# A change to a kernel

A Trainium2 kernel in raw Bass. Each change is traced through the code before it is run; then its result is given, and at the end why.

## The inputs

From the reference program:

~~~python
kernel_name = 'mk_decoder_postln_d2_seqx_r4_847a3f'
~~~

The reference program's inputs, by name, type and shape:

~~~text
x: float32 [16, 128, 512]
ctx_512: float32 [16, 128, 128]
L0_attn_wq: float32 [512, 512]
L0_attn_bq: float32 [512]
L0_attn_wk: float32 [128, 512]
L0_attn_bk: float32 [128]
L0_attn_wv: float32 [128, 512]
L0_attn_bv: float32 [128]
L0_attn_wo: float32 [512, 512]
L0_attn_bo: float32 [512]
L0_xattn_Wq: float32 [2048, 512]
L0_xattn_w_kc_q: float32 [16, 128, 384]
L0_xattn_w_kc_kv: float32 [16, 128, 128]
L0_xattn_W_qr: float32 [16, 384, 64]
L0_xattn_W_kr: float32 [16, 128, 64]
L0_xattn_Wo: float32 [512, 2048]
L0_ffn_w1: float32 [1408, 512]
L0_ffn_w2: float32 [1408, 512]
L0_ffn_w3: float32 [512, 1408]
L1_attn_Wqkv: float32 [512, 1536]
L1_attn_bqkv: float32 [1536]
L1_attn_Wout: float32 [512, 512]
L1_attn_bout: float32 [512]
L1_attn_slopes: float32 [16]
L1_xattn_Wq: float32 [512, 512]
L1_xattn_Wkv_expand: float32 [1024, 128]
L1_xattn_Wout: float32 [512, 512]
L1_ffn_gate_weight: float32 [8, 512]
L1_ffn_gate_up_weights: float32 [8, 704, 512]
L1_ffn_down_weights: float32 [8, 512, 352]
L1_ffn_shared_gate_up: float32 [1408, 512]
L1_ffn_shared_down: float32 [512, 704]
~~~

## The kernel

This version passes the check below. Parts that the changes do not touch are left out, as marked.

~~~python
import concourse.bass as bass
from concourse import mybir
from contextlib import ExitStack
F32 = mybir.dt.float32
F32R = mybir.dt.float32r
U32 = mybir.dt.uint32
ALU = mybir.AluOpType
ACT = mybir.ActivationFunctionType
AX = mybir.AxisListType.X
P = 128
B = 16
DM = 512
C = DM // P
GT = 4
G = B // GT
N = GT * P
H = 16
D = DM // H
KV = 4
XH = 16
XR = 64
# ... lines 22 to 24 left out
E = 8
# ... lines 26 to 35 left out
class Stats:
    def __init__(self, sb, i):
        self.six, self.mv = sb(f"six{i}", [P, 6]), sb(f"mv{i}", [P, 2])
        self.ve, self.rs, self.spare = sb(f"ve{i}", [P, 1]), sb(f"rs{i}", [P, 1]), sb(f"spare{i}", [P, 2])
class Transposer:
    def __init__(self, S, xth, xtl, sem, bank_of):
        self.S, self.xth, self.xtl, self.bank_of = S, xth, xtl, bank_of
        self.full, self.hi, self.lo = sem("xt_full"), sem("xt_hi"), sem("xt_lo")
    def on_pe(self, pe, t):
        S = self.S
# ... lines 46 to 51 left out
    def on_dve(self, dve, t):
        dve.wait_ge(self.hi, t + 1)
        cols = slice(t * P, (t + 1) * P)
        dve.tensor_tensor(self.xtl[:, :, cols], four(self.S.bank[self.bank_of(t)]), f32(self.xth[:, :, cols]),
                          ALU.subtract).then_inc(self.lo, 1)
class Chain:
    def __init__(self, eng, sem):
        self.eng, self.sem, self.base, self.k = eng, sem, 0, 0
    def mark(self, ins):
        ins.then_inc(self.sem, 1)
        self.k += 1
        return self.base + self.k
    def link(self, ins):
        self.eng.wait_ge(self.sem, self.mark(ins))
    def wait(self, value):
        self.eng.wait_ge(self.sem, value)
    def turn(self, start, g, per):
        self.base, self.k = start + g * per, 0
def products(pe, out, wh, wl, xh, xl, first, last, **kw):
    pe.matmul(out, wh, xh, start=first, stop=False, **kw)
    pe.matmul(out, wh, xl, start=False, stop=False, **kw)
    return pe.matmul(out, wl, xh, start=False, stop=last, **kw)
class Ahead:
    def __init__(self, ctx, nc):
        words = DM + 3 * P + 3 * XR + P + DM
        sb = lambda n, shape, dt=F32: ctx.enter_context(nc.sbuf_tensor(f"ahead_{n}", shape, dt))
        self.krh, self.krl = sb("krh", [P, XH * XR], F32R), sb("krl", [P, XH * XR], F32R)
        self.kv = sb("kv", [P, B, P])
# ... lines 80 to 85 stand in the diff
        self.xgh, self.xgl = sb("xgh", [P, C, N], F32R), sb("xgl", [P, C, N], F32R)
        self.wqh, self.wql = sb("wqh", [P, C, DM], F32R), sb("wql", [P, C, DM], F32R)
        self.decay_kv = [sb(n, [P, C, DM], F32R) for n in ("wkh", "wkl", "wvh", "wvl")]
        first, second, third, fourth = self.decay_kv
        self.causal_kv = [first[:, i:i + 1, :] for i in range(C)]
        self.causal_o = (second, fourth)
        self.cgh, self.cgl = third[:, 0, :], third[:, 1, :]
        self.qt, self.kt = sb("qt", [P, 2, C, N]), sb("kt", [P, 2, C, N])
        self.v = sb("v", [P, 2, GT, H * D])
class Phase:
    def __init__(self, nc, name):
        self.nc, self.name, self.ctx, self.sems = nc, name, ExitStack(), []
    def __enter__(self):
        return self
    def sb(self, name, shape, dt=F32):
        return self.ctx.enter_context(self.nc.sbuf_tensor(f"{self.name}_{name}", shape, dt))
    def sem(self, name):
        self.sems.append(self.ctx.enter_context(self.nc.semaphore(f"{self.name}_{name}")))
        return self.sems[-1]
# ... lines 105 to 132 left out
def norm_stats(dve, ch, row, st, S):
    dve.tensor_copy(st.spare[:, 0:1], S.mhalf[:, :])
    ch.link(dve.bn_stats(out=st.six[:, :], in_=row))
    dve.tensor_copy(st.spare[:, 1:2], S.mhalf[:, :])
    ch.link(dve.bn_aggr(out=st.mv[:, :], in_=st.six[:, :]))
    return dve.tensor_scalar(st.ve[:, :], st.mv[:, 1:2], EPS, None, ALU.add)
def attention_phase(nc, S, kind, w):
    nk = 1 if kind == "gqa" else C
    kc = 1 if kind == "causal" else C
    vw = (KV if kind == "gqa" else H) * D
    soft = kind != "decay"
    bias = kind != "causal"
    scale = D ** -0.5
    NPP = 2 if soft else 4
    with Phase(nc, kind) as phase:
        sb, sem = phase.sb, phase.sem
        if kind == "gqa":
# ... lines 150 to 155 left out
        else:
            xgh, xgl, wqh, wql = S.pair.xgh, S.pair.xgl, S.pair.wqh, S.pair.wql
            qt, kt, v = S.pair.qt, S.pair.kt, S.pair.v
            wkh, wkl, wvh, wvl = S.pair.decay_kv if kind == "decay" else S.pair.causal_kv
        if kind == "causal":
            woh, wol = S.pair.causal_o
        else:
            woh, wol = sb("woh", [P, C, DM], F32R), sb("wol", [P, C, DM], F32R)
# ... lines 164 to 169 stand in the diff
            sums, rec = sb("sums", [P, 2, H]), sb("rec", [P, 2, H])
            spread = sb("spread", [P, DM])
            rts, on = sb("rts", [P, DM]), sb("on", [P, 2, DM])
            maskr, identr = sb("maskr", [P, P], F32R), sb("identr", [P, P], F32R)
        if kind == "causal":
            cs = sb("cs", [P, B, P])
        if kind != "gqa":
            cgh, cgl = S.pair.cgh, S.pair.cgl
            nkh, nkl, nvh, nvl = S.pair.causal_kv
        if bias:
            bqk = sb("bqk", [P, 8])
            bvr = sb("bvr", [P, 1 if kind == "gqa" else vw])
            bor = sb("bor", [P, DM])
        if kind == "gqa":
# ... lines 184 to 187 left out
        if kind == "decay":
# ... lines 189 to 203 left out
        x_in = [sem(f"x_in{g}") for g in range(G)]
# ... lines 205 to 208 left out
        pp_full, pp_hi, free_d, free_a = sem("pp_full"), sem("pp_hi"), sem("free_d"), sem("free_a")
# ... lines 210 to 212 left out
        ve_done, rs_done, dve_chain, act_chain = sem("ve_done"), sem("rs_done"), sem("dve_chain"), sem("act_chain")
# ... lines 214 to 278 left out
        dve_frees = {e: k + 1 for k, e in enumerate(by_dve)}
# ... lines 280 to 283 left out
        def wait_freed(eng, e):
            if e in act_frees:
                eng.wait_ge(free_a, act_frees[e])
            else:
                eng.wait_ge(free_d, dve_frees[e])
# ... lines 289 to 303 left out
        def _(sp):
# ... lines 305 to 309 left out
            for p, (src, hi, lo) in enumerate(pieces):
# ... lines 311 to 320 left out
                if kind == "gqa" and p >= 1:
                    sp.dma_start(S.X[:, p * GT:(p + 1) * GT, :], S.x_dram[:, p * GT:(p + 1) * GT, :]).then_inc(x_in[p], 16)
# ... lines 323 to 327 left out
            if kind == "gqa":
# ... lines 329 to 334 left out
            if kind == "decay":
                sp.wait_ge(zero_set, 1)
                with sp.Fori(0, SLOTS // P) as i:
                    for slots in (S.x_slots, S.y_slots):
                        rows = slots.rearrange("(i p) n -> i p n", p=P)[bass.ds(i, 1)].rearrange("o p n -> (o p) n")
                        sp.dma_start(rows, zeros[:, :]).then_inc(slots_zero, 16)
# ... lines 341 to 343 left out
                sp.wait_ge(pp_full, place[("v", G - 1, GT - 1)] + 1)
                sp.wait_ge(s_full, 2 * (B - GT))
                sp.dma_start(next_q, S.cross["q"].rearrange("p c n -> p (c n)")).then_inc(next_q_in, 16)
                for i, n in enumerate("kv"):
                    sp.dma_start(next_kv[:, i, :], S.cross[n].rearrange("p c n -> p (c n)")).then_inc(next_kv_in, 16)
        @block.gpsimd
# ... lines 350 to 355 stand in the diff
                pool.wait_ge(pp_full, place[("x", b, h)] + 1)
# ... lines 357 to 362 stand in the diff
                if what == "x" and bias and k > plan.index(("S", 0, 0)):
                    bias_row(b, h)
                elif what == "rec":
                    pool.wait_ge(rec_done, b + 1)
                    if b >= 1:
# ... lines 368 to 374 stand in the diff
        @block.scalar
        def _(act):
            ac = Chain(act, act_chain)
            if kind == "gqa":
# ... lines 379 to 382 left out
            def split(p):
                src, hi, lo = pieces[p]
                n = src.shape[1] * src.shape[2]
                if kind == "gqa" and p == 1:
# ... lines 387 to 391 left out
            def split_q():
                for c in range(C):
                    if kind == "gqa":
# ... lines 395 to 399 left out
            def constants():
                if soft:
# ... lines 402 to 404 left out
                    act.activation(maskr[:, :], (S.tril if kind == "gqa" else S.causal)[:, :], ACT.Copy).then_inc(const_hi, 1)
# ... lines 406 to 480 left out
        def _(dve):
            ch = Chain(dve, dve_chain)
            def split(p):
# ... lines 484 to 491 left out
                dve.tensor_tensor(flat(lo), whole, f32(flat(hi)), ALU.subtract).then_inc(ws_lo, 1)
            def constants():
                if kind == "decay":
                    dve.wait_ge(const_hi, 1)
                    upper16 = S.upper[:, :].unsqueeze(1).broadcast_to((P, H, P))
                    ch.link(dve.tensor_tensor(dec[:, :, :], dec[:, :, :], upper16, ALU.mult))
            def normalize(b):
                s = st[b % 2]
                row = S.X[:, b, :]
                dve.wait_ge(rs_done, b + 1)
                dve.tensor_scalar(row, row, s.mv[:, 0:1], s.rs[:, 0:1], ALU.subtract, ALU.mult).then_inc(x_normed, 1)
            def split_q():
                for c in range(C):
                    dve.wait_ge(wq_hi, c + 1)
                    if kind == "gqa":
# ... lines 507 to 510 left out
                    dve.tensor_tensor(wql[:, c, :], whole, f32(wqh[:, c, :]), ALU.subtract).then_inc(wq_lo, 1)
                if n_loads:
                    dve.wait_ge(const_in, 16 * n_loads)
            def biases():
                ch.link(dve.tensor_tensor(bt[:, :], bqk[:, :], brp[:, 0, :], ALU.mult))
                ch.link(dve.tensor_tensor(bsw[:, :], bsw[:, :], brp[:, 1, :], ALU.mult))
                ch.link(dve.tensor_tensor(bqk[:, :], bsw[:, :], bt[:, :], ALU.add))
# ... lines 518 to 523 stand in the diff
                        dve.tensor_tensor(wql[:, c, :], next_q[:, c * DM:(c + 1) * DM], f32(wqh[:, c, :]),
                                          ALU.subtract).then_inc(next_q_lo, 1)
                elif what == "nwkv":
                    for i, (hi, lo) in enumerate(((nkh, nkl), (nvh, nvl))):
                        dve.wait_ge(next_kv_hi, i + 1)
                        dve.tensor_tensor(lo[:, 0, :], next_kv[:, i, :], f32(hi[:, 0, :]), ALU.subtract).then_inc(next_kv_lo, 1)
                elif what == "wo":
                    dve.wait_ge(ws_hi, 1)
                    dve.tensor_tensor(flat(wol), ws[1], f32(flat(woh)), ALU.subtract).then_inc(ws_lo, 1)
                elif what in "qkv" and b == 0 and h == 0:
                    if what == "q":
                        split_q()
                        if kind == "gqa":
                            biases()
                    split("qkv".index(what) + 1)
                    if what == "v":
                        constants()
                if e in dve_frees:
                    if what == "out" and b:
                        normalize(b - 1)
                    dve.wait_ge(pp_full, place[e] + 1)
                bank = bank_of(e) if e in place else None
                if what == "nq":
                    dve.tensor_scalar(qt[:, 0, h, :], bank, scale, None, ALU.mult).then_inc(free_d, 1)
                elif what == "nk":
                    dve.tensor_copy(kt[:, 0, h, :], bank).then_inc(free_d, 1)
                elif what == "nv":
                    dve.tensor_copy(v[:, 0, h, :], bank).then_inc(free_d, 1)
                elif what in ("x", "c", "nx", "nc"):
# ... lines 553 to 555 left out
                    dve.tensor_tensor(lo, four(bank), f32(hi), ALU.subtract).then_inc(free_d, 1)
                elif what == "q":
# ... lines 558 to 564 left out
                    a.then_inc(free_d, 1)
                elif what == "k" and e in dve_frees:
# ... lines 567 to 571 left out
                    a.then_inc(free_d, 1)
                elif what == "v" and kind == "gqa" and h == 0:
                    dve.tensor_scalar(vt[:, :], bank, bvr[:, 0:1], None, ALU.add).then_inc(free_d, 1)
                elif what == "v" and kind == "gqa":
                    dve.tensor_copy(v[:, b % 2, :, :], four(bank)).then_inc(free_d, 1)
                elif what == "v":
# ... lines 578 to 582 left out
                    a.then_inc(free_d, 1)
# ... lines 584 to 586 left out
                elif what == "S":
                    dve.wait_ge(s_full, u + 1)
                    dve.tensor_tensor(pt[:, b % 2, 8 * h:8 * h + 8, :], unit_banks(h), dec[:, 8 * h:8 * h + 8, :],
                                      ALU.mult).then_inc(pt_done, 1)
                elif what == "kr":
                    dve.wait_ge(kr_hi, 1)
                    dve.tensor_tensor(S.ahead.krl[:, :], S.ahead.kr, f32(S.ahead.krh[:, :]), ALU.subtract).then_inc(kr_lo, 1)
                elif what == "T":
                    dve.wait_ge(pt_full, u + 1)
                    if kind == "gqa" and u == 2:
# ... lines 597 to 601 left out
                elif what == "pv" and soft:
                    dve.wait_ge(free_a, act_frees[("rt", b, 0)])
                    dve.tensor_tensor(on[:, b % 2, :], bank, rts[:, :], ALU.mult).then_inc(free_d, 1)
                elif what == "pv":
                    dve.wait_ge(pp_hi, hi_of[e])
                    dve.tensor_tensor(otl[:, b % 2, :], bank, f32(oth[:, b % 2, :]), ALU.subtract).then_inc(free_d, 1)
                elif what == "lo":
                    dve.wait_ge(oth_done, b + 1)
                    dve.tensor_tensor(otl[:, b % 2, :], on[:, b % 2, :], f32(oth[:, b % 2, :]),
                                      ALU.subtract).then_inc(otl_done, 1)
                elif what == "out":
                    row = S.X[:, b, :]
# ... lines 614 to 622 stand in the diff
                pe.wait_ge(turn_in, 16)
                for c in range(C):
# ... lines 625 to 635 left out
            if kind == "gqa":
                pe.wait_ge(S.ident_in, 16)
            for e in plan:
# ... lines 639 to 645 left out
                if what == "nx":
                    pe.wait_ge(x_normed, h + 1)
                    for c in range(C):
                        m = pe.transpose(bank[:, c * P:(c + 1) * P], S.X[:, h, c * P:(c + 1) * P], S.ident[:, :])
# ... lines 650 to 668 left out
                elif what == "x":
                    if kind == "gqa" and b == 0:
# ... lines 671 to 676 stand in the diff
                    if b == 1:
                        pe.wait_ge(x_in[0], 16)
                    for t in range(GT):
                        m = pe.transpose(bank[:, t * P:(t + 1) * P], cs[:, GT * b + t, :], S.ident[:, :])
                elif what in ("q", "k"):
                    if kind == "gqa" and e == ("q", 0, 0):
                        turn_weights()
                    if h == 0:
                        wait_freed(pe, ("c", b, 0) if what == "k" and kind == "causal" else ("x", b, GT - 1))
# ... lines 686 to 688 left out
                    src = [(cgh[:, :], cgl[:, :])] if what == "k" and kind == "causal" else \
                        [(xgh[:, c, :], xgl[:, c, :]) for c in range(C)]
                    for c, (xh, xl) in enumerate(src):
# ... lines 692 to 694 left out
                elif what == "v" and kind == "gqa":
# ... lines 696 to 711 left out
                elif what == "S":
# ... lines 713 to 723 left out
                    for j in range(4):
                        for x in range(2):
                            r = 2 * h + x
                            rows = slice(D * r, D * r + D)
# ... lines 728 to 746 left out
                elif what == "pv":
                    pe.wait_ge(pt_done, 2 * b + 2)
                    if not (kind == "causal" and b < GT):
                        wait_freed(pe, ("v", b // GT, 1 if kind == "gqa" else b % GT))
# ... lines 751 to 757 left out
                elif what == "out":
# ... lines 759 to 762 left out
                    if b == 0:
                        pe.wait_ge(ws_lo, 1 if kind == "causal" else 3)
# ... lines 765 to 771 left out
def latent_phase(nc, S, w):
    T = XH // 2
    GB = 2
    NG = B // GB
    NT = GB * P
    CB = DM + 3 * P + 3 * XR + P + DM
    with Phase(nc, "latent") as phase:
        sb, sem = phase.sb, phase.sem
        ahead2 = S.ahead.fold
        vl, vh = sb("vl", [P, XH, DM], F32R), sb("vh", [P, XH, DM], F32R)
        ch_, cl_ = sb("ch", [P, C, XH * XR], F32R), sb("cl", [P, C, XH * XR], F32R)
# ... lines 783 to 786 left out
        qt, kt = sb("qt", [P, 2, T, NT]), sb("kt", [P, 2, T, NT])
        pr, pt = sb("pr", [P, 8, P]), sb("pt", [P, 8, P])
        cth, ctl = sb("cth", [P, 2, N], F32R), sb("ctl", [P, 2, N], F32R)
# ... lines 790 to 795 stand in the diff
        last_use = [max((g for g in range(h) if staged[g] == staged[h]), default=None) for h in range(XH)]
        t1, t2 = pt[:, 0:4, :], pt[:, 4:8, :]
        turned = {("fv", 0, 0): [(0, 2)], ("q", 0, 0): [(2, 6)], ("q", 0, 1): [(6, 10), (10, 14)], ("fv", 9, 0): [(14, 16)]}
        turns = [rows for part in turned.values() for rows in part]
        kvr_in, kv_rot = sem("kvr_in"), sem("kv_rot")
        fold_in = S.fold_in + [sem(f"fold_in{i}") for i in range(2, 4)]
        pp_full, pp_hi, free_d, free_a = sem("pp_full"), sem("pp_hi"), sem("free_d"), sem("free_a")
        s_full, max_done, exp_done, p_norm = sem("s_full"), sem("max_done"), sem("exp_done"), sem("p_norm")
        pt_full, pt_done, out_done, y_free = sem("pt_full"), sem("pt_done"), sem("out_done"), sem("y_free")
        ct_full, ct_hi, ct_lo = sem("ct_full"), sem("ct_hi"), sem("ct_lo")
        ve_done, rs_done, dve_chain = sem("ve_done"), sem("rs_done"), sem("dve_chain")
# ... lines 807 to 810 left out
        units = [(0, 0), (1, 0), (0, 1), (1, 1)] + [(b, s) for b in range(GB, B) for s in range(2)]
        turn = {u: k for k, u in enumerate(units)}
        first = heads(0)[1:] + folds(0) + heads(0)[:1] + folds(1) + ks(0, 0, 1, 2, 3) + folds(2, 3) + qs(0, 0) + folds(4, 5, 6, 7) + qs(0, 1)
# ... lines 814 to 867 left out
        dve_frees = {e: k + 1 for k, e in enumerate(e for e in banked if e[0] != "fm")}
# ... lines 869 to 871 left out
        def wait_freed(eng, e):
            if e in act_frees:
                eng.wait_ge(free_a, act_frees[e])
            else:
                eng.wait_ge(free_d, dve_frees[e])
# ... lines 877 to 902 left out
        def wait_half_free(eng, e):
            what, b, i = e
            if what == "x" and i == 0 and b:
                eng.wait_ge(pp_full, place[("q", b - 1, 3)] + 1)
            if what == "c" and b:
                eng.wait_ge(pp_full, place[("k", b - 1, 3)] + 1)
# ... lines 909 to 911 left out
        def _(sp):
            for h in range(2, XH):
                if last_use[h] is not None:
                    sp.wait_ge(pp_full, place[("fc", last_use[h], 0)] + 1)
# ... lines 916 to 922 stand in the diff
        @block.scalar
        def _(act):
            act.dma_start(kvr[:, :, :], S.kv_rope).then_inc(kvr_in, 16)
            for e in plan:
# ... lines 927 to 940 left out
                elif what in ("E0", "E1"):
                    u = turn[(b, i)]
# ... lines 943 to 960 left out
        def _(dve):
            ch = Chain(dve, dve_chain)
            def rotate(lo, hi):
                n = hi - lo
                rows, a1, a2 = kv[:, lo:hi, :], t1[:, 0:n, :], t2[:, 0:n, :]
                for s in range(2):
                    to, fro = (slice(k * (P // 2), (k + 1) * (P // 2)) for k in (s, 1 - s))
                    sn = kvr[:, 1, to].unsqueeze(1).broadcast_to((P, n, P // 2))
                    a = dve.tensor_tensor(a1[:, :, to], rows[:, :, fro], sn, ALU.mult)
                ch.link(a)
                ch.link(dve.tensor_tensor(a2, rows, kvr[:, 0, :].unsqueeze(1).broadcast_to((P, n, P)), ALU.mult))
                dve.tensor_tensor(rows, a1, a2, ALU.add).then_inc(kv_rot, 1)
            def normalize(k, b):
                s = st[k % 2]
                row = S.X[:, b, :]
                dve.wait_ge(rs_done, k + 1)
# ... lines 977 to 982 stand in the diff
                        dve.wait_ge(kvr_in, 16)
# ... lines 984 to 989 stand in the diff
                    hi, lo = half_dst(*e)
                    dve.tensor_tensor(lo, half_src(what, S.bank[bank_no[e]]), f32(hi), ALU.subtract).then_inc(free_d, 1)
                elif e in ct_of:
# ... lines 993 to 996 left out
                    dve.tensor_tensor(ctl[:, x, :], S.bank[2 + x], f32(cth[:, x, :]), ALU.subtract).then_inc(ct_lo, 1)
                elif what in ("q", "k"):
                    dst = (qt if what == "q" else kt)[:, b % 2, 2 * i:2 * i + 2, :]
                    dve.wait_ge(pp_full, place[e] + 1)
                    dve.tensor_copy(dst, S.bank[bank_no[e]].rearrange("p (t n) -> p t n", n=NT)).then_inc(free_d, 1)
                elif what == "S":
                    dve.wait_ge(s_full, turn[(b, i)] + 1)
                    dve.tensor_reduce(nb[:, :], pair(0), AX, ALU.max, negate=True).then_inc(max_done, 1)
                elif what == "N":
                    dve.wait_ge(exp_done, turn[(b, i)] + 1)
                    ch.link(dve.reciprocal(rec[:, :], sums[:, :]))
                    dve.tensor_tensor(pr[:, :, :], pr[:, :, :], rec[:, :].unsqueeze(2).broadcast_to((P, 8, P)),
                                      ALU.mult).then_inc(p_norm, 1)
                elif what == "y":
                    k = ys[b] - 1
                    row = S.X[:, b, :]
                    if k:
# ... lines 1014 to 1022 stand in the diff
                what, b, i = e
                if e in place:
                    bank = S.bank[bank_no[e]]
                    if ahead[e] is not None:
                        wait_freed(pe, ahead[e])
                if what == "c":
                    pe.wait_ge(kv_rot, 1 if b == 0 else len(turns))
# ... lines 1030 to 1035 stand in the diff
                    wq, kcq, wqr, kckv, wo = folded(staged[b])
                    pe.wait_ge(fold_in[staged[b]], 16 * rounds[b])
                    for c in range(3):
# ... lines 1039 to 1064 left out
                elif what == "S":
# ... lines 1066 to 1071 left out
                    wait_freed(pe, ("q", b // GB, 2 * i + 1))
                    wait_freed(pe, ("k", b // GB, 2 * i + 1))
                    tok = slice((b % GB) * P, (b % GB + 1) * P)
                    for j in range(4):
                        for x in range(2):
                            rows = slice(XR * x, XR * (x + 1))
# ... lines 1078 to 1091 left out
                elif what in ("ct0", "ct1"):
                    x = int(what == "ct1")
                    pe.wait_ge(pt_done, turn[(b, i)] + 1)
                    pe.matmul(S.bank[2 + x], kv[:, b, :], pt[:, 4 * x:4 * x + 4, :].rearrange("p j t -> p (j t)"),
                              start=True, stop=True).then_inc(ct_full, 1)
                elif what in ("out0", "out1"):
                    x = int(what == "out1")
                    pe.wait_ge(ct_lo, 2 * turn[(b, i)] + x + 1)
                    if b < GB:
                        wait_freed(pe, ("fv", 8 * i + 7, 0))
                    elif i == 0 and x == 0:
                        pe.wait_ge(y_free, ys[b - 2])
# ... lines 1104 to 1112 left out
def ternary_ffn_phase(nc, S, w):
    J = NF0
    with Phase(nc, "ternary") as phase:
        sb, sem = phase.sb, phase.sem
# ... lines 1117 to 1120 left out
        below = sb("below", [P, 3, DM])
        tot, thr = sb("tot", [P, 3]), sb("thr", [P, 3, 2])
# ... lines 1123 to 1128 stand in the diff
        below_done, quant = sem("below_done"), sem("quant")
        gate_full, up_full, sig_done = sem("gate_full"), sem("up_full"), sem("sig_done")
        hf_done, hh_done, hl_done = sem("hf_done"), sem("hh_done"), sem("hl_done")
        down_done, y_free = sem("down_done"), sem("y_free")
        ve_done, rs_done, dve_chain = sem("ve_done"), sem("rs_done"), sem("dve_chain")
# ... lines 1134 to 1137 left out
        def over_tokens(eng, body):
            body(0, True)
            with eng.Fori(1, G) as g:
# ... lines 1141 to 1147 left out
        @block.gpsimd
        def _(pool):
# ... lines 1150 to 1161 stand in the diff
                                       op=ALU.pow).then_inc(rs_done, 1)
        @block.scalar
        def _(act):
            for t in range(GT):
                xt.on_act(act, t)
            def body(g, first):
                for j in range(J + 1):
                    if j < J:
# ... lines 1170 to 1173 left out
                        if first:
# ... lines 1175 to 1183 left out
        def _(dve):
            ch = Chain(dve, dve_chain)
# ... lines 1186 to 1188 left out
            for m in range(3):
                for s in range(2):
                    sign = 0.5 if s == 0 else -0.5
                    dve.tensor_scalar(thr[:, m, s:s + 1], yb[0][:, m:m + 1], sign / (F0 * DM), sign * 1e-8,
                                      ALU.mult, ALU.add).then_inc(thr_done, 1)
            dve.wait_ge(thr_done, 6)
            def compare(j):
                for m in range(3):
                    dve.wait_ge(below_done, 3 * j + m + 1)
                    dve.scalar_tensor_tensor(out=wq[:, j, m, :], in0=raw[:, j % RB, m, :], scalar=thr[:, m, 0:1],
                                             in1=below[:, m, :], op0=ALU.is_gt, op1=ALU.subtract).then_inc(quant, 1)
# ... lines 1200 to 1202 left out
            def stats(g, i):
                norm_stats(dve, ch, S.X[:, g * GT + i, :], st[i], S).then_inc(ve_done, 1)
            def normalize(g, i):
                row = S.X[:, g * GT + i, :]
                dve.wait_ge(rs_done, g * GT + (i + 1))
                dve.tensor_scalar(row, row, st[i].mv[:, 0:1], st[i].rs[:, 0:1], ALU.subtract, ALU.mult)
            def body(g, first):
                if not first:
                    ch.turn(0, g - 1, 2 * GT)
                for j in range(J + 1):
                    if first and j < J:
# ... lines 1214 to 1217 left out
                    if j < J:
# ... lines 1219 to 1222 left out
                        dve.tensor_tensor(hf[:, j % 2, :], sg[:, j % 2, :], up[j % 2][:, :], ALU.mult).then_inc(hf_done, 1)
                    if j >= 1:
# ... lines 1225 to 1230 stand in the diff
                        stats(g - 1, j - 1)
                    if not first and GT < j <= 2 * GT:
                        normalize(g - 1, j - GT - 1)
                for i in range(GT):
                    row = S.X[:, g * GT + i, :]
                    dve.wait_ge(down_done, g * (J * GT) + ((J - 1) * GT + i + 1))
# ... lines 1237 to 1247 stand in the diff
            pe.matmul(yb[0][:, 0:3], S.ones_f[:, :], tot[:, :], start=True, stop=True).then_inc(total, 1)
            for t in range(GT):
# ... lines 1250 to 1252 left out
            def body(g, first):
                toks = bass.ds(g * N, N)
                def ups(dst, m, j):
                    if first:
                        pe.wait_ge(quant, 3 * j + m + 1)
                    for c in range(C):
                        for n, x in enumerate((xth, xtl)):
# ... lines 1260 to 1262 left out
                def down(j):
                    pe.wait_ge(hl_done, g * J + (j + 1))
                    if first:
                        pe.wait_ge(quant, 3 * j + 3)
                    for i in range(GT):
                        for n, h in enumerate((hh, hl)):
# ... lines 1269 to 1271 left out
                for j in range(J):
                    if j >= 2:
                        pe.wait_ge(sig_done, g * J + (j - 1))
                    ups(gate[j % 2], 0, j).then_inc(gate_full, 1)
                    if j >= 2:
# ... lines 1277 to 1282 stand in the diff
                    if j >= 2:
                        down(j - 2)
                    if first and j >= 2 and beside[j]:
# ... lines 1286 to 1289 left out
                if first:
# ... lines 1291 to 1293 left out
def shared_ffn_phase(nc, S, w):
# ... lines 1295 to 1303 left out
    with Phase(nc, "shared") as phase:
        sb, sem = phase.sb, phase.sem
# ... lines 1306 to 1318 left out
        before, past = scratch[:, 0, :], scratch[:, :, :].rearrange("p a n -> p (a n)")[:, 0:TILES * E].rearrange("p (i e) -> p i e", e=E)
# ... lines 1320 to 1333 left out
        down_done, y_free = sem("down_done"), sem("y_free")
# ... lines 1335 to 1372 left out
        def _(pool):
            pool.wait_ge(slots_done, 1)
            for t in range(B):
                for k in range(2):
                    at = bass.IndirectOffsetOnAxis(ap=S.pos[:, k * B + t:k * B + t + 1], axis=0)
                    pool.indirect_dma_start(S.x_slots, at, S.X[:, t, :], None).then_inc(scattered, 16)
# ... lines 1379 to 1419 left out
        def _(dve):
# ... lines 1421 to 1424 left out
            def low_part(s, cuts, k, done):
                dve.wait_ge(w_hi, done + k + 1)
                a, z = cuts[k], cuts[k + 1]
                dve.tensor_tensor(wel[:, s, a:z], raw[:, a:z], f32(weh[:, s, a:z]), ALU.subtract).then_inc(w_lo, 1)
# ... lines 1429 to 1439 left out
            dve.tensor_tensor(lg[:, :, :], lg[:, :, :], b8(mx[:, :]), ALU.subtract).then_inc(diff_done, 1)
# ... lines 1441 to 1505 left out
            def body(s, last):
                if s == 1:
                    low_part(0, [0, WE], 0, B_DONE)
                for m in halves(dve, s):
                    t = m * Q
                    def sums(gg):
                        if s == 0:
                            dve.wait_ge(scattered, m * (2 * 16 * 2 * GT) + (gg + 1) * 16 * 2 * GT)
                        for i in range(GT):
                            row = S.X[:, bass.ds(m * (2 * GT) + (gg * GT + i), 1), :].rearrange("p a n -> p (a n)")
                            dve.wait_ge(down_done, t * GT + GT * (2 * Q * s) + (gg * J * GT + (J - 1) * GT + i + 1))
                            dve.tensor_tensor(row, row, yb[i][:, :], ALU.add).then_inc(y_free, 1)
                    for q in range(Q + 1):
                        if q >= 1:
                            b, r = (q - 1) % 2, rows_of(s, q - 1)
                            dve.wait_ge(hh_done, t + (2 * Q * s + q))
                            dve.tensor_tensor(hl[r, b, :], hf[r, b, :], f32(hh[r, b, :]), ALU.subtract).then_inc(hl_done, 1)
# ... lines 1523 to 1526 left out
                        if q < Q:
# ... lines 1528 to 1536 left out
                            dve.tensor_tensor(hf[r, q % 2, :], sg[r, q % 2, :], risen[r, :], ALU.mult).then_inc(hf_done, 1)
# ... lines 1538 to 1545 left out
        def _(pe):
# ... lines 1547 to 1582 left out
            def body(s, last):
                for m in halves(pe, s):
# ... lines 1585 to 1587 left out
                    def down(q):
# ... lines 1589 to 1592 left out
                        if j == 0 and q:
                            pe.wait_ge(y_free, m * (2 * GT) + (B * s + (q // J) * GT))
# ... lines 1595 to 1627 left out
def expert_ffn_phase(nc, S, w):
# ... lines 1629 to 1635 left out
    with Phase(nc, "expert") as phase:
        sb, sem = phase.sb, phase.sem
# ... lines 1638 to 1646 left out
        six, mv = sb("six", [P, B, 6]), sb("mv", [P, B, 2])
        ve, rs, shift = (sb(n, [P, B]) for n in ("ve", "rs", "shift"))
# ... lines 1649 to 1663 left out
        six_done, mv_done, ve_done, rs_done = sem("six_done"), sem("mv_done"), sem("ve_done"), sem("rs_done")
        shift_done, x_done, stored = sem("shift_done"), sem("x_done"), sem("stored")
        def rows(t, i):
# ... lines 1667 to 1670 left out
        def _(sp):
            def load(i):
                sp.dma_start(xin[:, i % NX, :], rows(S.x_slots, i)).then_inc(x_in[i % NX], 16)
            def load_score(i):
                sp.dma_start(sc[:, i % NX:i % NX + 1], rows(S.s_slots, i)).then_inc(s_in[i % NX], 16)
# ... lines 1676 to 1681 left out
            for i in range(TILES):
# ... lines 1683 to 1686 left out
                sp.dma_start(rows(S.y_slots, i), ys[:, i % 2, :]).then_inc(y_out[i % 2], 16)
                if i + NX < TILES:
                    load_score(i + NX)
            for t in range(B):
                sp.wait_ge(x_done, t + 1)
                sp.dma_start(S.out_dram[:, t, :], S.X[:, t, :]).then_inc(stored, 16)
            sp.wait_ge(stored, 16 * B)
        @block.gpsimd
        def _(pool):
# ... lines 1696 to 1725 left out
            def norm(k):
                lo, hi = sets[k]
                pool.wait_ge(ve_done, k + 1)
                pool.tensor_tensor(out=rs[:, lo:hi], in0=ve[:, lo:hi], in1=S.mhalf[:, :].broadcast_to((P, hi - lo)),
                                   op=ALU.pow).then_inc(rs_done, 1)
            pool.wait_ge(w_ready, E)
            landed(E - 2)
            for t in range(B):
                pool.indirect_dma_start(S.X[:, t, :], None, S.y_slots, slots(t), compute_op=ALU.add).then_inc(low_added[t], 16)
# ... lines 1735 to 1775 left out
        def _(dve):
            def tokens(i):
# ... lines 1778 to 1780 left out
                dve.tensor_tensor(xgl[:, i % 2, :, :], four(tr), f32(xgh[:, i % 2, :, :]), ALU.subtract).then_inc(tr_lo, 1)
            tokens(0)
            for i in range(TILES):
# ... lines 1784 to 1787 left out
                dve.tensor_tensor(hf[:, i % 2, :], sg[:, i % 2, :], up[i % 2][:, 0:F1], ALU.mult).then_inc(hf_done, 1)
# ... lines 1789 to 1793 left out
                dve.tensor_tensor(htl[:, i % 2, :], ht[:, 0:HW], f32(hth[:, i % 2, :]), ALU.subtract).then_inc(ht_lo, 1)
            def spread(k):
                lo, hi = sets[k]
                dve.wait_ge(mv_done, hi)
                dve.tensor_scalar(ve[:, lo:hi], mv[:, lo:hi, 1], EPS, None, ALU.add).then_inc(ve_done, 1)
            def shifts(k):
                lo, hi = sets[k]
                dve.wait_ge(rs_done, k + 1)
                dve.scalar_tensor_tensor(out=shift[:, lo:hi], in0=mv[:, lo:hi, 0], scalar=-1.0, in1=rs[:, lo:hi],
                                         op0=ALU.mult, op1=ALU.mult).then_inc(shift_done, 1)
            ends = [hi - 1 for lo, hi in sets]
            for n in range(B + 2):
                if n < B:
                    dve.wait_ge(low_added[n], 16)
                    dve.wait_ge(yg_in[n], 16)
                    dve.tensor_tensor(S.X[:, n, :], S.X[:, n, :], yg[n], ALU.add).then_inc(high_added, 1)
                if 1 <= n <= B:
                    dve.wait_ge(high_added, n)
                    dve.bn_stats(out=six[:, n - 1, :], in_=S.X[:, n - 1, :]).then_inc(six_done, 1)
                if n >= 2:
                    dve.wait_ge(six_done, n - 1)
                    dve.bn_aggr(out=mv[:, n - 2, :], in_=six[:, n - 2, :]).then_inc(mv_done, 1)
# ... lines 1816 to 1878 left out
def build(nc, a, out, phases=6):
    with ExitStack() as ctx:
        S = Shared()
        def sb(n, shape, dt=F32):
            return ctx.enter_context(nc.sbuf_tensor(n, shape, dt))
        S.psum = ctx.enter_context(nc.psum_tensor("banks", [P, 8, N], F32))
        S.bank = [S.psum[:, i, :] for i in range(8)]
        S.X = sb("X", [P, B, DM])
        S.ident, S.ones_f = sb("ident", [P, P]), sb("ones_f", [P, P])
        S.mhalf, S.iota = sb("mhalf", [P, 1]), sb("iota", [P, E])
        S.warm = sb("warm", [P, 1])
        S.tern_part = sb("tern_part", [P, 3 * G])
        S.dist = sb("dist", [P, P])
        S.x_dram = a[""]["x"].rearrange("b p n -> p b n")
        S.ctx_dram = a[""]["ctx"].rearrange("b p n -> p b n")
        S.out_dram = out.rearrange("b p n -> p b n")
        S.x_slots, S.y_slots = (nc.dram_tensor(n, (SLOTS, DM), F32).ap() for n in ("x_slots", "y_slots"))
        S.pos, S.free_at = sb("pos", [P, 2 * B], U32), sb("free_at", [P, E], U32)
        S.landed_at = sb("landed_at", [P, E], U32)
        S.s_slots = nc.dram_tensor("s_slots", (SLOTS, 1), F32).ap()
        S.ring, S.owner1 = sb("ring", [P, TILES], U32), sb("owner1", [P, TILES], U32)
        S.score = sb("score", [P, 2 * B])
        S.ternary = a["ternary"]["w"]
        S.rope_turn, S.rope_cols, S.kv_rope = a[""]["rope_turn"], a[""]["rope_cols"], a[""]["kv_rope"]
        S.latent = a["latent"]
        masks = ctx.enter_context(ExitStack())
        S.tril, S.upper, S.causal = (masks.enter_context(nc.sbuf_tensor(n, [P, P], F32)) for n in ("tril", "upper", "causal"))
        loaded, S.ones_set = ctx.enter_context(nc.semaphore("tables_in")), ctx.enter_context(nc.semaphore("ones_set"))
        S.x0_in = [ctx.enter_context(nc.semaphore(f"x0_in{i}")) for i in range(GT)]
        S.fold_in = [ctx.enter_context(nc.semaphore(f"fold_in{i}")) for i in range(2)]
        S.loaded, S.ident_in, S.kv_in = loaded, ctx.enter_context(nc.semaphore("ident_in")), ctx.enter_context(nc.semaphore("kv_in"))
        ahead = ctx.enter_context(ExitStack())
        S.ahead = Ahead(ahead, nc)
        S.tables = [(S.tril, a[""]["tril"]), (S.upper, a[""]["upper"]), (S.causal, a[""]["causal"]), (S.dist, a[""]["dist"]), (S.iota, a[""]["iota"])]
        with nc.Block() as block:
            @block.sync
            def _(sp):
                for i in range(GT):
                    sp.dma_start(S.X[:, i, :], S.x_dram[:, i, :]).then_inc(S.x0_in[i], 16)
# ... lines 1918 to 1936 left out
        S.pair, S.cross = Pair(pair, nc), a["cross1"]
# ... lines 1938 to 1958 left out
def layouts(i):
# ... lines 1960 to 1962 left out
    def rows(t):
# ... lines 1964 to 1968 left out
    turn = lambda t: t.reshape(KV, H // KV, D, -1).transpose(1, 0, 2, 3).reshape(DM, -1)
# ... lines 1970 to 2008 left out
def tables():
# ... lines 2010 to 2031 left out
    o = {"expert.route": route, "ident": np.eye(P), "tril": np.where(d >= 0, 1.0, 0.0), "upper": np.where(d <= 0, 1.0, 0.0),
         "causal": np.where(d >= 0, 0.0, -1e38), "dist": np.maximum(-d, 0), "iota": np.tile(np.arange(E), (P, 1)),
# ... lines 2034 to 2050 left out
~~~

## The check

Each version is built for the chip and then run in the instruction-level simulator with its race detector on. The run must end, and the outputs must be finite and agree with the reference within bounds. A version can fail by a data race, a semaphore race, a deadlock, NaN or inf, wrong values, a read of memory that it has not written, or a refusal by the build. The simulator fills memory that was never written with NaN and refuses most reads of bytes that still belong to an earlier tile. The race detector takes semaphore waits and drains, with what follows from them, as order. Queue order serves between TensorE's matmuls and transposes, except in the row-tile case below; on another engine it does not order a compute instruction's write after an earlier compute instruction's read, whatever the distance. It also counts as data races, when nothing orders them, two engines on one PSUM bank and 32-partition quadrant, reads included; two matmuls from different row tiles of one tiling mode into one bank and quadrant; and two Pool instructions in which different Q7 cores both read or both write the same 16 partitions, the cores being counted from each operand's start partition. A wait on an engine's compute instruction covers its earlier compute instructions. Most reads of SBUF or PSUM bytes last written under another tensor's name are refused, padding included.

## Change 1, to the kernel above

~~~diff
--- before.py
+++ after.py
@@ -80,6 +80,27 @@
         self.folds = ExitStack()
         self.fold = [self.folds.enter_context(nc.sbuf_tensor(f"ahead_fold{i}", [P, words], F32)) for i in range(2)]
         self.kr = self.fold[1][:, 0:XH * XR]
+class Late:
+    def __init__(self, S, sb, sem, rows):
+        self.S, self.rows = S, rows
+        self.st = [Stats(sb, f"_late{i}") for i in range(len(rows))]
+        self.ve, self.rs, self.chain, self.normed = sem("late_ve"), sem("late_rs"), sem("late_chain"), sem("late_normed")
+    def on_dve_stats(self, dve):
+        ch = Chain(dve, self.chain)
+        for st, row in zip(self.st, self.rows):
+            norm_stats(dve, ch, self.S.X[:, row, :], st, self.S).then_inc(self.ve, 1)
+    def on_pool(self, pool):
+        for k, st in enumerate(self.st):
+            pool.wait_ge(self.ve, k + 1)
+            pool.tensor_tensor(out=st.rs[:, :], in0=st.ve[:, :], in1=self.S.mhalf[:, :], op=ALU.pow).then_inc(self.rs, 1)
+    def on_dve_normalize(self, dve):
+        for k, (st, row) in enumerate(zip(self.st, self.rows)):
+            dve.wait_ge(self.rs, k + 1)
+            x = self.S.X[:, row, :]
+            dve.tensor_scalar(x, x, st.mv[:, 0:1], st.rs[:, 0:1], ALU.subtract, ALU.mult).then_inc(self.normed, 1)
+    def wait_row(self, eng, row):
+        if row in self.rows:
+            eng.wait_ge(self.normed, self.rows.index(row) + 1)
 class Pair:
     def __init__(self, ctx, nc):
         sb = lambda n, shape, dt=F32: ctx.enter_context(nc.sbuf_tensor(f"pair_{n}", shape, dt))
@@ -164,6 +185,8 @@
         pt = sb("pt", [P, 2, H, P])
         oth, otl = sb("oth", [P, 2, DM], F32R), sb("otl", [P, 2, DM], F32R)
         st = [Stats(sb, i) for i in range(2)]
+        late = Late(S, sb, sem, {"gqa": [], "decay": list(range(B - GT, B)), "causal": [B - 1]}[kind])
+        normed_here = B if kind == "causal" else B - 1
         if soft:
             pr = sb("pr", [P, 2, 8, P])
             nb = sb("nb", [P, 2, 8])
@@ -350,6 +373,8 @@
         def _(pool):
             if kind == "decay":
                 pool.memset(zeros[:, :], 0.0).then_inc(zero_set, 1)
+            if kind == "causal":
+                late.on_pool(pool)
             if bias:
                 pool.wait_ge(const_in, 16 * n_loads)
             def bias_row(b, h):
@@ -357,6 +382,8 @@
                 row = S.X[:, GT * b + h, :]
                 pool.tensor_tensor(out=row, in0=row, in1=bor[:, :], op=ALU.add).then_inc(x_biased, 1)
             for k, (what, b, h) in enumerate(plan):
+                if kind == "decay" and (what, b, h) == ("q", 0, 1):
+                    late.on_pool(pool)
                 if bias and (what, b, h) == ("S", 0, 0):
                     for _, g, i in [e for e in plan[:k] if e[0] == "x"]:
                         bias_row(g, i)
@@ -368,7 +395,7 @@
                         pool.wait_ge(pp_full, place[("rt", b - 1, 0)] + 1)
                     by_head = rec[:, b % 2, :].rearrange("p (r j) -> p j r", j=4).unsqueeze(3).broadcast_to((P, 4, 4, D))
                     pool.tensor_copy(spread[:, :].rearrange("p (j r d) -> p j r d", r=4, d=D), by_head).then_inc(spread_done, 1)
-                elif what == "out":
+                elif what == "out" and b < normed_here:
                     pool.wait_ge(ve_done, b + 1)
                     pool.tensor_tensor(out=st[b % 2].rs[:, :], in0=st[b % 2].ve[:, :], in1=S.mhalf[:, :],
                                        op=ALU.pow).then_inc(rs_done, 1)
@@ -518,6 +545,10 @@
             for e in plan:
                 what, b, h = e
                 u = 2 * b + h
+                if e == {"decay": ("q", 0, 1), "causal": ("x", 1, 0)}.get(kind):
+                    late.on_dve_stats(dve)
+                if e == {"decay": ("q", 0, 3), "causal": ("S", 0, 0)}.get(kind):
+                    late.on_dve_normalize(dve)
                 if what == "nwq":
                     for c in range(C):
                         dve.wait_ge(next_q_hi, c + 1)
@@ -614,9 +645,11 @@
                     if bias:
                         dve.wait_ge(x_biased, b + 1)
                     dve.tensor_tensor(row, row, bank, ALU.add).then_inc(free_d, 1)
-                    dve.wait_ge(free_d, dve_frees[e])
-                    norm_stats(dve, ch, row, st[b % 2], S).then_inc(ve_done, 1)
-            normalize(B - 1)
+                    if b < normed_here:
+                        dve.wait_ge(free_d, dve_frees[e])
+                        norm_stats(dve, ch, row, st[b % 2], S).then_inc(ve_done, 1)
+            if normed_here == B:
+                normalize(B - 1)
         @block.tensor
         def _(pe):
             def turn_weights():
@@ -671,6 +704,7 @@
                         pe.wait_ge(S.x0_in[h], 16)
                     elif kind == "gqa" and h == 0:
                         pe.wait_ge(x_in[b], 16)
+                    late.wait_row(pe, GT * b + h)
                     for c in range(C):
                         m = pe.transpose(bank[:, c * P:(c + 1) * P], S.X[:, GT * b + h, c * P:(c + 1) * P], S.ident[:, :])
                 elif what == "c":
@@ -790,6 +824,7 @@
         fm = sb("fm", [P, 2, XR])
         nb, sums, rec = sb("nb", [P, 8]), sb("sums", [P, 8]), sb("rec", [P, 8])
         st = [Stats(sb, i) for i in range(2)]
+        late = Late(S, sb, sem, [B - 1])
         fold = [t[:, :] for t in ahead2] + [t[:, 1, :, :].rearrange("p t n -> p (t n)")[:, 0:CB] for t in (qt, kt)]
         staged = [h % 4 if h < 8 else 2 + h % 2 for h in range(XH)]
         rounds = [sum(staged[g] == staged[h] for g in range(h + 1)) for h in range(XH)]
@@ -916,7 +951,8 @@
                 sp.dma_start(fold[staged[h]], w["fold"][h]).then_inc(fold_in[staged[h]], 16)
         @block.gpsimd
         def _(pool):
-            for k in range(B):
+            late.on_pool(pool)
+            for k in range(B - 1):
                 pool.wait_ge(ve_done, k + 1)
                 pool.tensor_tensor(out=st[k % 2].rs[:, :], in0=st[k % 2].ve[:, :], in1=S.mhalf[:, :],
                                    op=ALU.pow).then_inc(rs_done, 1)
@@ -977,6 +1013,8 @@
                 dve.tensor_scalar(row, row, s.mv[:, 0:1], s.rs[:, 0:1], ALU.subtract, ALU.mult)
             for e in plan:
                 what, b, i = e
+                if e == ("q", 0, 0):
+                    late.on_dve_stats(dve)
                 for rows in turned.get(e, ()):
                     if rows[0] == 0:
                         dve.wait_ge(S.kv_in, 16)
@@ -984,6 +1022,8 @@
                     else:
                         dve.wait_ge(kv_rot, turns.index(rows))
                     rotate(*rows)
+                if e == ("q", 0, 0):
+                    late.on_dve_normalize(dve)
                 if e in hi_of:
                     dve.wait_ge(pp_hi, hi_of[e])
                     wait_half_free(dve, e)
@@ -1014,9 +1054,9 @@
                         normalize(k - 1, [c for c in ys if ys[c] == k][0])
                     dve.wait_ge(out_done, 2 * turn[(b, 1)] + 2)
                     dve.tensor_tensor(row, row, S.bank[6 + b % 2], ALU.add).then_inc(y_free, 1)
-                    dve.wait_ge(y_free, k + 1)
-                    norm_stats(dve, ch, row, st[k % 2], S).then_inc(ve_done, 1)
-            normalize(B - 1, B - 1)
+                    if k < B - 1:
+                        dve.wait_ge(y_free, k + 1)
+                        norm_stats(dve, ch, row, st[k % 2], S).then_inc(ve_done, 1)
         @block.tensor
         def _(pe):
             for e in plan:
@@ -1030,6 +1070,7 @@
                     for t in range(GB):
                         m = pe.transpose(bank[:, t * P:(t + 1) * P], kv[:, GB * b + t, :], S.ident[:, :])
                 elif what == "x":
+                    late.wait_row(pe, GB * b + i)
                     for c in range(C):
                         m = pe.transpose(bank[:, c * P:(c + 1) * P], S.X[:, GB * b + i, c * P:(c + 1) * P], S.ident[:, :])
                 elif what == "fm":
@@ -1123,6 +1164,7 @@
         sg, hf = sb("sg", [P, 2, N]), sb("hf", [P, 2, N])
         hh, hl = sb("hh", [P, 2, N], F32R), sb("hl", [P, 2, N], F32R)
         st = [Stats(sb, i) for i in range(GT)]
+        late = Late(S, sb, sem, [B - 1])
         gate, up, yb = S.bank[0:2], S.bank[2:4], S.bank[4:8]
         raw_in = [sem(f"raw_in{b}") for b in range(RB)]
         summed, total, thr_done = sem("summed"), sem("total"), sem("thr_done")
@@ -1150,12 +1192,14 @@
             pool.wait_ge(thr_done, 6)
             for j in range(J):
                 pool.wait_ge(raw_in[j % RB], 16 * (j // RB + 1))
+                if j == 4:
+                    late.on_pool(pool)
                 for m in range(3):
                     if j:
                         pool.wait_ge(quant, 3 * (j - 1) + m + 1)
                     pool.tensor_scalar(below[:, m, :], raw[:, j % RB, m, :], thr[:, m, 1:2], None,
                                        ALU.is_lt).then_inc(below_done, 1)
-            with pool.Fori(0, G) as g:
+            with pool.Fori(0, G - 1) as g:
                 for i in range(GT):
                     pool.wait_ge(ve_done, g * GT + (i + 1))
                     pool.tensor_tensor(out=st[i].rs[:, :], in0=st[i].ve[:, :], in1=S.mhalf[:, :],
@@ -1225,6 +1269,10 @@
                         q = (j - 1) % 2
                         dve.wait_ge(hh_done, g * J + j)
                         dve.tensor_tensor(hl[:, q, :], hf[:, q, :], f32(hh[:, q, :]), ALU.subtract).then_inc(hl_done, 1)
+                    if first and j == 1:
+                        late.on_dve_stats(dve)
+                    if first and j == 3:
+                        late.on_dve_normalize(dve)
                     if first and j + 2 < J:
                         compare(j + 2)
                     if not first and 1 <= j <= GT:
@@ -1237,11 +1285,6 @@
                     dve.tensor_tensor(row, row, yb[i][:, :], ALU.add).then_inc(y_free, 1)
                 dve.wait_ge(y_free, g * GT + GT)
             over_tokens(dve, body)
-            ch.turn(0, G - 1, 2 * GT)
-            for i in range(GT):
-                stats(G - 1, i)
-            for i in range(GT):
-                normalize(G - 1, i)
         @block.tensor
         def _(pe):
             pe.wait_ge(summed, 1)
@@ -1277,6 +1320,7 @@
                         pe.wait_ge(hf_done, g * J + (j - 1))
                     if first:
                         for t in beside[j]:
+                            late.wait_row(pe, t)
                             xt.on_pe(pe, t)
                         if j == 2:
                             pe.wait_ge(xt.lo, 2 * GT)
~~~

### Trace

1. Hunks in order.
   - New class `Late`: Stats per row, and semaphores `late_ve`, `late_rs`, `late_chain`, `late_normed`.
   - Attention: `late` rows are [] for gqa, 12..15 for decay and [15] for causal. `normed_here` is 15, 15 and 16.
   - Attention Pool: `late.on_pool` at the start (causal) or at `("q", 0, 1)` (decay). The `out` power step is limited to b < `normed_here`.
   - Attention DVE: stats and normalize hooks at the top of the plan loop. The stats of the last row and the tail `normalize(B - 1)` become conditional.
   - Attention PE: `wait_row` before the x transposes.
   - Latent: row 15 is late, the Pool loop shrinks to 15, hooks sit at `("q", 0, 0)`, and the tail is removed.
   - Ternary: row 15 is late, Pool hook at j == 4, DVE hooks at j == 1 and j == 3, Pool `Fori(0, G - 1)`, tail for the last four rows removed, and `wait_row` before `xt.on_pe`.

2. Does every omitted row find a later phase? The late lists fit the order gqa, latent, ternary, decay, causal. Gqa leaves 15 and latent takes [15]. Latent leaves 15 and ternary takes [15]. Ternary leaves 12..15 and decay takes `range(B - GT, B)` = 12..15. Decay leaves 15 and causal takes [B - 1]. Causal has `normed_here` = 16 and keeps its tail, so the shared phase gets whole rows. The `build` lines that call the phases are left out, but the sets match exactly in this order.

3. Inside `Late`, row k: `bn_stats` is linked on `late_chain` (marks 2k+1, 2k+2 with `bn_aggr`), then `ve` increments `late_ve`. For four rows the chain ends at 8 with base 0, on a semaphore separate from `dve_chain`. Is `st.mv` safe for the normalize? `ch.link(dve.bn_aggr(...))` waits for it. Is `st.rs` safe? Pool waits `late_ve >= k + 1` and DVE waits `late_rs >= k + 1`. The in-place write of X follows `bn_stats`, whose completion was waited on. Each row has its own Stats, so no buffer is reused. Pool's pow reads two SBUF [P,1] operands, the same form as the `st[b % 2]` step, with no PSUM operand. All operands start at partition 0, so the quadrants of DVE and the Q7 shares agree.

4. Attention, last `out`, b = 15, for gqa and decay. DVE calls `normalize(14)`, waiting `rs_done >= 15`. Pool ran b = 0..14, giving 15. DVE then adds into row 15 and increments `free_d`, with no stats. `ve_done` ends at 15 and nobody shown waits for 16. `x_normed` is awaited by `nx` only up to h + 1 = 4. The dropped `free_d` wait protected only the dropped `bn_stats`. For causal the test b < 16 is always true and the old path stands.

5. The last add is not waited on inside its block; does the next phase's `bn_stats` of row 15 race with it? The earlier ending was also an unwaited DVE write of that row, read by another engine in the next phase. Phase exit is left out (lines 105 to 132), so the boundary's order cannot be shown from a printed line. Nothing in the diff alters it, though the reader is now DVE.

6. Decay progress. Pool waits `const_in`, then at `("q", 0, 1)` waits `late_ve` 1..4. DVE gives those at its own `("q", 0, 1)`, before any wait on Pool. DVE waits `late_rs` 1..4 at `("q", 0, 3)`, later by the last index. PE waits for `late_normed` only at x(3, h): index h + 1, thus 1, 2, 3, 4. If x(3, ·) stood before q(0, 3) this would block, but `xgh` is one [P, C, N] buffer holding a group, so group 3 follows the projections of group 0.

7. Bias in decay: does `bias_row` touch rows 12..15 before they are normalized? It waits `pp_full` for `("x", b, h)`, and that transpose follows `late.wait_row`. The final residual add waits `x_biased`, so DVE has its own normalize covered transitively.

8. Causal: stats at `("x", 1, 0)`, normalize at `("S", 0, 0)`. Pool starts with `late.on_pool`, waiting `late_ve >= 1`. If S(0,0) preceded x(1,0) in the plan, DVE would wait on `late_rs` while the stats lay behind it, a deadlock. The plan is left out. Group 0's x, q, k and v are made in decay as `nx`, `nq`, `nk`, `nv`, so opening causal with group 1's transposes is natural. No printed line contradicts it. Row 15 is read by PE at x(3,3) after `late_normed >= 1`, and DVE's add follows `pp_full` of `out`.

9. Latent. Pool first waits `late_ve >= 1`; DVE produces it at `("q", 0, 0)`, before any `y`. Between stats and normalize comes `rotate(2, 6)`, which waits `kv_rot` from earlier DVE work and uses `ch`, not the late chain. Then Pool runs k = 0..14. DVE at y k = 15 normalizes k = 14 with `rs_done >= 15`, adds, and skips stats. The old `normalize(B - 1, B - 1)` shows that k = 15 is row 15, which matches ternary's list. PE's x(7,1) gives GB*b+i = 15 and waits.

10. Ternary in the first pass. DVE j = 0 does compare(2); j = 1 does stats, then compare(3); j = 2 does compare(4); j = 3 normalizes, then compare(5). Pool reaches j = 4 after below(3), which needs `quant` up to 9, that is compare(2), done at j = 0. It then waits `late_ve >= 1` from j = 1, does the pow and writes below(4). Compare(4) at DVE j = 2 waits `below_done` 13..15, after the pow. Hence `late_rs` is at 1 before DVE asks at j = 3. No cycle lies between DVE and Pool.

11. Does PE block DVE before j = 3? DVE's gate and up work for j = 3 precedes the normalize, so a `wait_row(pe, 15)` at j <= 3 would hang. `beside` is left out. The wait `xt.lo, 2 * GT` at j == 2 says that tokens up to 7 are done there, leaving eight more for the remaining j, with 15 last. That places 15 well past j = 3.

12. Ternary loop counts. Stats of g - 1 run for g = 1..3, so `ve_done` reaches 12. Pool's `Fori(0, G - 1)` covers g = 0..2, waiting up to 12. The normalizes wait `rs_done` up to 12. The dropped `ch.turn(0, G - 1, 2 * GT)` belonged to group 3 only. The body's closing `y_free` wait remains. Row 15's residual add in g = 3 follows `down_done`, behind PE's wait on `late_normed`.

13. Names and space. `six_late0` and the like are new under each phase prefix. One Stats is 12 words, 48 bytes; decay adds four. The total cannot be formed and the growth is small. Four semaphores per phase come through `phase.sem`, like the others.

14. Weighing: no printed line yields a fault. The riskiest new access is the in-place normalize of row 15 beside PE's transpose, closed by `late.wait_row` on `late_normed`. The remaining doubt is a deadlock from unseen plan order in causal or from `beside` in ternary. The forecast is that the version should pass.

Verdict before the run: it passes the check (chance of passing: 83 in 100).

### Result

The version passed the check.

## Why change 1 passed

A near version deadlocked:

~~~text
DeadlockException: Deadlock detected!
simulate(): machine quiescent with 38 timeline(s) still parked — deadlock:
  core 0 I-7766: parked on SemWait { wait: SyncWait { sync_type: semaphore, id: 202, ant_name: Some("ternary_quant"), wait_mode: sem_ge_imm, wait_value: Some(9), wait_reg: None }, receive_overhead_ns: 0 }
  core 0 I-7793: parked on SemWait { wait: SyncWait { sync_type: semaphore, id: 191, ant_name: Some("ternary_late_ve"), wait_mode: sem_ge_imm, wait_value: Some(1), wait_reg: None }, receive_overhead_ns: 35 }
[cut]
~~~

From that version to this one:

~~~diff
--- before.py
+++ after.py
@@ -1193,5 +1193,5 @@
             for j in range(J):
                 pool.wait_ge(raw_in[j % RB], 16 * (j // RB + 1))
-                if j == 2:
+                if j == 4:
                     late.on_pool(pool)
                 for m in range(3):
~~~

The easiest place to break is the first ternary pass, where Pool and DVE feed each other in turn. DVE issues `late.on_dve_stats(dve)` only at `j == 1`, after `compare(2)` at j = 0. That compare waits `below_done` 7 to 9, which Pool gives in its own j = 2 trip.

This version calls `late.on_pool(pool)` under `if j == 4:`. By then below(2) and below(3) are issued, so DVE can pass `compare(2)`, run the stats and raise `late_ve`. Pool's power step in turn precedes the `late.on_dve_normalize(dve)` wait at j = 3. `compare(4)` at DVE j = 2 needs `below_done` 13 to 15, which follow the power step.

With `if j == 2:` Pool waits `ternary_late_ve` >= 1 before below(2). `below_done` stays at 6, DVE stays in `compare(2)`, and the stats behind it never run. The message shows that `ternary_late_ve` wait parked. It also shows `ternary_quant` >= 9 parked: `compare(2)` would bring quant from 6 to 9. The engine of that second wait is not named; it is likely one on an unprinted line. The deciding rule comes from the code: each queue issues in order and both waits need the other side.

On a chip. No chip run of this version is shown, and a pass in the simulator leaves that open.

The trace in hindsight. The forecast was right, and step 10 decided it: it recounts `quant` up to 9 for Pool's j = 3, stats at DVE j = 1, and `below_done` 13 to 15 for `compare(4)`. All of these hold against the code. It did not try an earlier Pool trip, where the cycle appears. Steps 2, 5, 6, 8 and 11 rested on left-out lines: the phase order, the phase boundary, the decay and causal plans, and `beside`. The pass settles for the checker that row 15 crosses the boundary without a race, that causal's plan does not put `("S", 0, 0)` first, and that `beside` does not ask for row 15 too early.

To carry over. When a wait on another engine's new result is inserted into a loop that already hands work back and forth with that engine, check that the result is issued before the other engine needs any trip of this loop that lies behind the new wait.
